# A change to a kernel

A Trainium2 kernel in raw Bass. Each change is traced through the code before it is run; then its result is given, and at the end why.

## The inputs

From the reference program:

~~~python
kernel_name = 'mk_gnn_ffn_d1_gnn_r8_1ee2d4'
~~~

The reference program's inputs, by name, type and shape:

~~~text
x: float32 [1250, 512]
src: int32 [41250]
dst: int32 [41250]
L0_gnn_wc: float32 [512, 512]
L0_gnn_wn: float32 [512, 512]
L0_gnn_bias: float32 [512]
L0_ffn_Wr: float32 [512, 8]
L0_ffn_br: float32 [8]
L0_ffn_W1: float32 [8, 512, 512]
L0_ffn_b1: float32 [8, 512]
L0_ffn_W2: float32 [8, 512, 512]
L0_ffn_b2: float32 [8, 512]
~~~

## The kernel

This version passes the check below. Parts that the changes do not touch are left out, as marked.

~~~python
import numpy as np
import concourse.bass as bass
from concourse import mybir
from contextlib import ExitStack
P = 128
H = 512
KC = H // P
N = 1250
E_EDGES = 41250
NEXP = 8
NT = -(-N // P)
LAST = N - (NT - 1) * P
NS = NT * P
# ... lines 14 to 21 left out
WC = WIN * SB
# ... lines 23 to 25 left out
ROW = H + 2
TOKT = (N - NEXP) // P + NEXP
SLOTS = TOKT * P
PAD_SRC, PAD_DST = 16384, 8192
N_PAD_EDGES = ETP * P - E_EDGES
EPS = 1e-5
# ... lines 32 to 39 stand in the diff
ACT_TILES_0 = [r for r in range(TPC) if r % 8]
BASE = [P * r // TPC - MARGIN for r in range(TPC)]
# ... lines 42 to 56 left out
T_TRI = T_ID + P
T_IOTA = T_TRI + P
# ... lines 59 to 65 stand in the diff
T_WIDE = HB * P
def tables():
    t = np.zeros((P, T_COLS + T_WIDE), np.float32)
    p = np.arange(P)
    t[:, T_ID:T_ID + P] = np.eye(P)
    t[:, T_TRI:T_TRI + P] = p[:, None] < p[None, :]
    t[:, T_IOTA:T_IOTA + WC] = np.arange(WC)
# ... lines 73 to 81 stand in the diff
    t[:, T_DIFF:T_DIFF + P] = d
    t[:, T_TRI8:T_COLS] = np.tril(np.ones((NEXP, NEXP)), -1).reshape(-1)
    t[:, T_COLS:] = np.arange(T_WIDE)
    return t
def wait_for(eng, sem, n):
    if not isinstance(n, int) or n > 0:
        eng.wait_ge(sem, n)
# ... lines 89 to 98 stand in the diff
    ALU, ACT, AX = mybir.AluOpType, mybir.ActivationFunctionType, mybir.AxisListType.X
    beta_rows = nc.dram_tensor("beta_rows", (NS, H), f32, kind="Internal").ap()
    node_rows = nc.dram_tensor("node_rows", (NS, ROW), f32, kind="Internal").ap()
    ctx = ExitStack()
    with ctx:
        def sb(name, shape, dt):
            return ctx.enter_context(nc.sbuf_tensor(name, shape, dt))
        def pb(name, shape, dt=f32):
            return ctx.enter_context(nc.psum_tensor(name, shape, dt))
        def sem(name):
# ... lines 109 to 118 left out
        with nc.sbuf_tensor("adj", [P, NT, NS], f16) as adj:
            with nc.sbuf_tensor("w_graph", [P, 2, KC, H], f32) as w_graph:
                pass
            with nc.sbuf_tensor("lhs", [P, 2, NT, P], f32r) as lhs:
                pass
        wn_sb, wc_sb = w_graph[:, 0, :, :], w_graph[:, 1, :, :]
        mid = sb("mid", [P, NT * NS // 2 + 2 * KC * H], f32)
        rows = mid[:, 0:TOKT * ROW].rearrange("p (j c) -> p j c", j=TOKT)
# ... lines 127 to 132 left out
        gather_at = mid[:, g0 + ETP:g0 + 2 * ETP].bitcast(i32)
        xrow = sb("xrow", [P, NT * ROW], f32)
        X = xrow[:, :].rearrange("p (i c) -> p i c", i=NT)
        xT = sb("xT", [P, KC * P], f32)
        y_out = xrow[:, 0:H]
        b2_b = xrow[:, NT * ROW - NEXP * H:]
        hid = sb("hid", [P, H], f32)[:, :]
        xn = sb("xn", [P, H], f32)
        bias_b = sb("bias_b", [P, H], f32)
# ... lines 142 to 148 stand in the diff
        not_top = tabs[:, T_PLACE:T_PLACE + NT * NEXP].rearrange("p (i e) -> p i e", i=NT)
        tri8 = tabs[:, T_TRI8:T_COLS].rearrange("p (e f) -> p e f", e=NEXP)
        padding = tabs[:, T_PAD:T_PAD + NT]
        diff = sb("diff", [P, P], f16)
        trib = sb("trib", [P, P], bf16)
        onesb = sb("onesb", [P, P], bf16)
        onesf = sb("onesf", [P, P], f32)
        iota16 = sb("iota16", [P, WC], f16)
        r0 = W1_LATE * KC * H
        raw = w1_sb[:, r0:r0 + 2 * 3 * P].bitcast(i32).rearrange("p (a c) -> p a c", a=2)
        rawf = w1_sb[:, r0 + 6 * P:r0 + 12 * P].rearrange("p (a c) -> p a c", a=2)
        lane = w1_sb[:, r0 + 12 * P:r0 + 12 * P + ETP].bitcast(i32)
        block_i = w1_sb[:, r0 + 16 * P:r0 + 16 * P + ETP].bitcast(i32)
        missed = w1_sb[:, r0 + 20 * P:r0 + 20 * P + ETP]
        src_i = lists[:, 0:ETP].bitcast(i32)
# ... lines 164 to 174 left out
        flag_i = sb("flag_i", [P, 1], i32)
# ... lines 176 to 180 left out
        gather_col = sb("gather_col", [P, 1], i32)
        wr_sb = sb("wr_sb", [P, KC, NEXP], f32)
        br_b = sb("br_b", [P, NEXP], f32)
        b1_rows = sb("b1_rows", [NEXP * KC, P], f32)
        b1T = sb("b1T", [P, NEXP * KC], f32)
        used = [TOKT * ROW]
        def carve(n):
            used[0] += n
            assert used[0] <= NT * NS // 2 + 2 * KC * H
# ... lines 190 to 195 stand in the diff
        tiles_to = sb("tiles_to", [P, NEXP], f32)
        first_slot = sb("first_slot", [P, NEXP], f32)
        past = carve(TOKT * NEXP).rearrange("p (j e) -> p j e", j=TOKT)
        exp_f = sb("exp_f", [P, TOKT], f32)
        exp_i = sb("exp_i", [P, TOKT], i32)
        exp_hot = carve(TOKT * NEXP).rearrange("p (j e) -> p j e", j=TOKT)
        b1_sel = sb("b1_sel", [P, TOKT, KC], f32)
        b1_col = sb("b1_col", [P, KC], f32)
# ... lines 204 to 215 stand in the diff
        bankT = pb("bankT", [P, H])
        bankB = pb("bankB", [P, H])
        bankC = pb("bankC", [P, H])
        bankR = pb("bankR", [P, H])
        names = """src_loaded dst_loaded tables_loaded small_loaded wc_loaded w1_loaded w2_loaded pad_rows_zero
            edge_pads_set iota_ready consts_ready edges_float edges_turned src_out dst_out stats_ready
            var_ready std_ready rstd_ready xn_ready bias_added xT_turned xT_ready beta_done beta_hi
# ... lines 223 to 229 stand in the diff
            b1col_ready""".split()
        S = {n: sem(n) for n in names}
        x_loaded = [sem(f"x_loaded{i}") for i in range(NT)]
        wn_loaded = [sem(f"wn_loaded{c}") for c in range(KC)]
        rows_got = [sem(f"rows_got{j}") for j in range(AHEAD)]
        def s(name):
            return S[name]
# ... lines 237 to 240 left out
        def _(sp):
            sp.dma_start(X[:, 0, 0:H], x[0:P, :]).then_inc(x_loaded[0], 16)
            sp.wait_ge(s("edge_pads_set"), 1)
            for a, (ids, loaded) in enumerate(((src, "src_loaded"), (dst, "dst_loaded"))):
# ... lines 245 to 247 left out
                full = (E_EDGES - 2 * P * P) // P
                at = (2 * P + full) * P
                sp.dma_start(raw[0:full, a, 2 * P:3 * P],
                             ids[2 * P * P:at].rearrange("(t e) -> t e", e=P)).then_inc(s(loaded), 16)
                sp.dma_start(raw[full:full + 1, a, 2 * P:2 * P + E_EDGES - at],
                             ids[at:E_EDGES].rearrange("(t e) -> t e", t=1)).then_inc(s(loaded), 16)
# ... lines 254 to 273 left out
            def store_rows():
                with sp.Fori(0, NT) as i:
                    sp.wait_ge(s("x1_kept"), i + 1)
                    sp.wait_ge(s("rows_kept"), i + 1)
                    sp.dma_start(node_rows[bass.ds(i * P, P), :],
                                 X[:, bass.ds(i, 1), :].squeeze(1)).then_inc(s("rows_stored"), 16)
# ... lines 280 to 282 left out
            with sp.Else():
                sp.wait_ge(s("lhs_ready"), 3)
                sp.dma_start(wide_iota, tab[:, T_COLS:]).then_inc(s("wide_loaded"), 16)
                def store_beta(i):
                    sp.wait_ge(s("beta_whole"), i + 1)
                    sp.dma_start(beta_rows[bass.ds(i * P, P), :], whole_beta).then_inc(s("beta_stored"), 16)
# ... lines 289 to 301 left out
        def _(pool):
            pool.dma_start(tabs[:, :], tab[:, 0:T_COLS]).then_inc(s("tables_loaded"), 16)
# ... lines 304 to 309 left out
            pool.dma_start(br_b[:, :], br.partition_broadcast(P)).then_inc(s("small_loaded"), 16)
            pool.dma_start(wr_sb[:, :, :], Wr.rearrange("(k p) n -> p k n", p=P)).then_inc(s("small_loaded"), 16)
            pool.dma_start(b1_rows[:, :], b1.rearrange("e (c p) -> (e c) p", p=P)).then_inc(s("small_loaded"), 16)
            def take_wait(took, col):
                pool.tensor_tensor(taker[:, col:col + 1], eps[:, :], eps[:, :], ALU.add).then_inc(took, 1)
            last_node, last_beta = pool.to_reg(N - 1), pool.to_reg(NS - 1)
            pool.wait_ge(s("small_loaded"), 64)
            with pool.Fori(0, NT) as i:
                pool.wait_ge(s("xn_ready"), i + 1)
                pool.tensor_tensor(X[:, bass.ds(i, 1), 0:H].squeeze(1), X[:, bass.ds(i, 1), 0:H].squeeze(1),
                                   bias_b[:, :], ALU.add).then_inc(s("bias_added"), 1)
# ... lines 321 to 324 left out
            with pool.Else():
                pool.wait_ge(s("beta_stored"), 16 * NT)
                pool.wait_ge(s("slow_lists"), 2)
                def gather(t, h):
                    wait_for(pool, s("edge_summed"), t + h * ETP)
                    pool.tensor_copy(gather_col[:, :], gather_at[:, bass.ds(t, 1)]).then_inc(s("col_ready"), 1)
# ... lines 331 to 336 left out
                for h in range(2):
                    gather(0, h)
# ... lines 339 to 348 stand in the diff
                pool.indirect_dma_start(rows[:, j, :], None, node_rows,
                                        bass.IndirectOffsetOnAxis(ap=node_i[:, j:j + 1], axis=0),
# ... lines 351 to 359 left out
            with pool.Fori(1, TOKT) as j:
                store_result(j)
        @block.scalar
        def _(act):
            def bank_evac(c, q):
                nc.scalar.activation(chunk[:, :, q * QN:(q + 1) * QN],
                                     bankA[q][:, 0:QC].rearrange("p (d s) -> p s d", s=SB), ACT.Copy,
                                     accum_out=bank_sums[:, bass.ds(c * QB + q, 1)]).then_inc(s("bank_out"), 1)
            def turned_evac(c, k):
                n = min(TURN, SB - k * TURN) * P
                act.wait_ge(s("turned"), c * ROUNDS + (k + 1))
                nc.scalar.copy(adj[:, bass.ds(c, 1), k * TURN * P:k * TURN * P + n].squeeze(1),
                               bankR[:, 0:n]).then_inc(s("turned_out"), 1)
            def widen(i, par, d0=0, d1=NT):
                nc.scalar.copy(lhs[:, par, d0:d1, :], adj[:, d0:d1, bass.ds(i * P, P)]).then_inc(s("lhs_ready"), 1)
# ... lines 375 to 390 left out
            def body(i, first=False, final=False):
# ... lines 392 to 414 left out
                nc.scalar.copy(beta[:, 0, bass.ds(i, 1), :].squeeze(1), bankB[:, :]).then_inc(s("beta_hi"), 1)
# ... lines 416 to 449 left out
            def second_norm(i):
                act.wait_ge(s("var2_ready"), i + 1)
                nc.scalar.activation(std2[:, :], mv2[:, 1:2], ACT.Sqrt, bias=eps[:, 0:1]).then_inc(s("std2_ready"), 1)
                nc.scalar.copy(X[:, bass.ds(i, 1), 0:H].squeeze(1), part[:, :]).then_inc(s("x1_kept"), 1)
                act.wait_ge(s("xn2_turned"), i + 1)
                wait_for(act, s("logits_done"), i)
# ... lines 456 to 476 left out
            act.wait_ge(s("shift_ready"), 1)
            nc.scalar.activation(expo[:, :, :], shifted[:, :, :], ACT.Exp).then_inc(s("exp_ready"), 1)
# ... lines 479 to 481 left out
            def relu(j):
                act.wait_ge(s("h_turned"), j + 1)
                act.wait_ge(s("b1col_ready"), j + 1)
                for c in range(KC):
                    last = nc.scalar.activation(hidT[:, c * P:(c + 1) * P], bankC[:, c * P:(c + 1) * P], ACT.Relu,
# ... lines 487 to 489 left out
            with act.Fori(0, TOKT - 1) as j:
# ... lines 491 to 494 left out
        def _(dve):
            V = nc.vector
            ch = Chain(dve, s("dve_pre"))
# ... lines 498 to 500 left out
            dve.wait_ge(s("stats_ready"), 1)
            V.bn_aggr(mv[:, :], stats[:, :]).then_inc(s("var_ready"), 1)
# ... lines 503 to 509 stand in the diff
            dve.wait_ge(s("rstd_ready"), 1)
            V.tensor_scalar(xn[:, :], X[:, 0, 0:H], mv[:, 0:1], rstd[:, :], ALU.subtract,
                            ALU.mult).then_inc(s("xn_ready"), 1)
# ... lines 513 to 521 left out
            V.tensor_scalar(lane_half[:, :], lane, 0.5, None, ALU.add)
            dve.wait_ge(s("dst_out"), 1)
            ch.link(V.scalar_tensor_tensor(key, dst_f, float(SB), block_i, ALU.mult, ALU.add))
            V.tensor_tensor(key, key, tabs[:, T_BASE:T_BASE + ETP], ALU.subtract).then_inc(s("iota_ready"), 1)
            dve.wait_ge(s("iota_ready"), 2)
            def add_alpha(i):
                dve.wait_ge(s("alpha_done"), i + 1)
                dve.wait_ge(s("bias_added"), i + 1)
                V.tensor_tensor(X[:, bass.ds(i, 1), 0:H].squeeze(1), X[:, bass.ds(i, 1), 0:H].squeeze(1),
                                bankC[:, :], ALU.add).then_inc(s("alpha_added"), 1)
            def body(i, first=False, second=False, final=False):
                on_act = ACT_TILES_0 if first else ACT_TILES
                for g in range(NG):
# ... lines 535 to 546 left out
                    if g == 0:
                        if first:
                            dve.wait_ge(x_loaded[1], 16)
                        if not final:
                            V.bn_stats(stats[:, :], X[:, bass.ds(i + 1, 1), 0:H].squeeze(1)).then_inc(s("stats_ready"), 1)
# ... lines 552 to 555 left out
                    if g == 3 and not final:
                        dve.wait_ge(s("std_ready"), i + 2)
                        V.reciprocal(rstd[:, :], std[:, :]).then_inc(s("rstd_ready"), 1)
                    if g == 4 and not final:
                        dve.wait_ge(s("rstd_ready"), i + 2)
                        dve.wait_ge(s("xT_turned"), i + 1)
                        V.tensor_scalar(xn[:, :], X[:, bass.ds(i + 1, 1), 0:H].squeeze(1), mv[:, 0:1], rstd[:, :],
                                        ALU.subtract, ALU.mult).then_inc(s("xn_ready"), 1)
                    if g == 7 and second:
                        ch.link(V.tensor_scalar(missed, key, float(WC), None, ALU.is_ge))
                        ch.link(V.scalar_tensor_tensor(missed, key, 0.0, missed, ALU.is_lt, ALU.add))
                        V.tensor_reduce(checks[:, 0:1], missed, AX, ALU.add).then_inc(s("iota_ready"), 1)
                    if g == 9:
                        dve.wait_ge(s("beta_hi"), i + 1)
                        V.tensor_tensor(beta[:, 1, bass.ds(i, 1), :].squeeze(1), bankB[:, :],
                                        beta[:, 0, bass.ds(i, 1), :].squeeze(1), ALU.subtract).then_inc(s("beta_rest"), 1)
            body(0, first=True)
            dve.wait_ge(x_loaded[2], 16)
            body(1, second=True)
            for i in range(3, NT):
                dve.wait_ge(x_loaded[i], 16)
            with dve.Fori(2, NT - 1) as i:
# ... lines 578 to 581 left out
            ch.link(V.tensor_reduce(count[:, :], bank_sums[:, :], AX, ALU.max))
            V.tensor_scalar(checks[:, 1:2], count[:, :], float(ADJ_EXACT), None, ALU.is_ge).then_inc(s("sums_checked"), 1)
            dve.wait_ge(s("checks_summed"), 1)
            ch.link(V.tensor_reduce(flag_f[:, :], bankB[:, 0:2], AX, ALU.add))
            V.tensor_scalar(flag_i[:, :], flag_f[:, :], float(N_PAD_EDGES), None, ALU.subtract).then_inc(s("flag_ready"), 1)
            dve.wait_ge(s("b1_turned"), 1)
            V.tensor_copy(b1T[:, :], bankC[:, 0:NEXP * KC]).then_inc(s("b1_ready"), 1)
            def second_norm(i, ch):
# ... lines 590 to 592 left out
                dve.wait_ge(s("std2_ready"), i + 1)
                ch.link(V.reciprocal(mv2[:, 1:2], std2[:, :]))
# ... lines 595 to 600 stand in the diff
                def graph_out(i, par):
                    c = Chain(dve, s("dve_fast"), i * 4)
                    Xi = X[:, bass.ds(i, 1), 0:H].squeeze(1)
                    dve.wait_ge(s("counts_done"), i + 1)
                    c.link(V.tensor_tensor(count[:, :], bankA[2 + par][:, 0:1], padding[:, bass.ds(i, 1)], ALU.add))
                    c.link(V.reciprocal(rcount[:, :], count[:, :]))
                    dve.wait_ge(s("sums_done"), i + 1)
                    wait_for(dve, s("x1_kept"), i)
                    V.scalar_tensor_tensor(part[:, :], bankA[par][:, :], rcount[:, 0:1], Xi, ALU.mult, ALU.add).then_inc(s("x1_ready"), 1)
                    dve.wait_ge(s("x1_ready"), i + 1)
                    second_norm(i, c)
# ... lines 612 to 620 stand in the diff
                    wait_for(dve, s("beta_stored"), i * 16)
                    V.tensor_tensor(whole_beta, beta[:, 0, bass.ds(i, 1), :].squeeze(1),
                                    beta[:, 1, bass.ds(i, 1), :].squeeze(1), ALU.add).then_inc(s("beta_whole"), 1)
                rejoin(0)
                with dve.Fori(1, NT) as i:
                    rejoin(i)
                V.tensor_scalar(gather_at, dst_f, float(NS - 1), None, ALU.min).then_inc(s("slow_lists"), 1)
                dve.wait_ge(s("wide_loaded"), 16)
                for h in range(2):
                    V.tensor_scalar(src_rel, src_i, float(h * T_WIDE), None, ALU.subtract).then_inc(s("slow_lists"), 1)
                    dve.wait_ge(s("slow_lists"), 2 + h)
                    def wide(t):
                        wait_for(dve, s("edge_summed"), t + h * ETP)
                        V.tensor_scalar(wide_hot, wide_iota, src_rel[:, bass.ds(t, 1)], None,
                                        ALU.is_equal).then_inc(s("wide_ready"), 1)
                    wide(0)
                    with dve.Fori(1, ETP) as t:
                        wide(t)
                    dve.wait_ge(s("edge_summed"), (h + 1) * ETP)
                    c = Chain(dve, s("dve_slow"), 2 * HB * h)
                    sums = [bankA[0], bankA[1], bankA[2], bankA[3], bankT]
                    for b in range(HB):
                        i = h * HB + b
                        c.link(V.tensor_tensor(count[:, :], bankB[:, b:b + 1], padding[:, i:i + 1], ALU.add))
                        c.link(V.reciprocal(rcount[:, :], count[:, :]))
                        V.scalar_tensor_tensor(X[:, i, 0:H], sums[b][:, :], rcount[:, 0:1], X[:, i, 0:H],
                                               ALU.mult, ALU.add).then_inc(s("slow_x1"), 1)
                dve.wait_ge(s("slow_x1"), NT)
                def block_norm(i):
                    wait_for(dve, s("x1_kept"), i)
                    wait_for(dve, s("xn2_ready"), i)
                    V.tensor_copy(part[:, :], X[:, bass.ds(i, 1), 0:H].squeeze(1)).then_inc(s("x1_ready"), 1)
                    dve.wait_ge(s("x1_ready"), i + 1)
                    second_norm(i, Chain(dve, s("dve_slow"), 4 * HB + i * 2))
# ... lines 655 to 708 stand in the diff
                                    tiles_to[:, :].unsqueeze(1).broadcast_to(ft), ALU.is_ge))
            ch.link(V.tensor_reduce(exp_f[:, :], past[:, :, :], AX, ALU.add))
            ch.link(V.tensor_scalar(exp_f[:, :], exp_f[:, :], float(NEXP - 1), None, ALU.min))
            V.tensor_copy(exp_i[:, :], exp_f[:, :]).then_inc(s("experts_ready"), 1)
            ch.link(V.tensor_tensor(exp_hot[:, :, :], iota8.unsqueeze(1).broadcast_to(ft),
                                    exp_f[:, :].unsqueeze(2).broadcast_to(ft), ALU.is_equal))
            dve.wait_ge(s("b1_ready"), 1)
            b1v = b1T[:, :].rearrange("p (e c) -> p c e", c=KC)
            assert TOKT * NEXP <= H
            for c in range(KC):
                prod = (bias_b, part)[c % 2][:, 0:TOKT * NEXP].rearrange("p (j e) -> p j e", e=NEXP)
                ch.link(V.tensor_tensor(prod, exp_hot[:, :, :], b1v[:, c:c + 1, :].broadcast_to(ft), ALU.mult))
                last = V.tensor_reduce(b1_sel[:, :, c:c + 1].squeeze(2), prod, AX, ALU.add)
            ch.link(last)
            def xs_norm(j):
                wait_for(dve, s("xs_turned"), j)
                r = rows[:, bass.ds(j, 1), :].squeeze(1)
                V.tensor_scalar(xn[:, :], r[:, 0:H], r[:, H:H + 1], r[:, H + 1:H + 2], ALU.subtract,
                                ALU.mult).then_inc(s("xs_ready"), 1)
            def h_evac(j):
                dve.wait_ge(s("h_done"), j + 1)
                V.tensor_copy(hid, bankB[:, :]).then_inc(s("h_out"), 1)
                wait_for(dve, s("hT_ready"), j)
                V.tensor_copy(b1_col[:, :], b1_sel[:, bass.ds(j, 1), :].squeeze(1)).then_inc(s("b1col_ready"), 1)
            def add_b2(j):
                e = dve.value_load(exp_i[0:1, bass.ds(j, 1)], min_val=0, max_val=NEXP - 1)
                r = rows[:, bass.ds(j, 1), 0:H].squeeze(1)
                V.scalar_tensor_tensor(r, b2_b[:, bass.ds(e * H, H)], gate_s[:, bass.ds(j, 1)], r, ALU.mult,
                                       ALU.add).then_inc(s("b2_added"), 1)
            def result(j):
# ... lines 739 to 741 left out
                r = rows[:, bass.ds(j, 1), :].squeeze(1)
                V.tensor_copy(row_at[:, :], out_i[:, bass.ds(j, 1)])
                V.scalar_tensor_tensor(y_out, bankA[0][:, :], gate_s[:, bass.ds(j, 1)], r[:, 0:H], ALU.mult,
# ... lines 745 to 755 stand in the diff
            dve.wait_ge(s("at_slots"), 2)
# ... lines 757 to 762 stand in the diff
                if first:
                    dve.wait_ge(s("b2_loaded"), 16)
# ... lines 765 to 770 left out
            with dve.Fori(AHEAD - 1, TOKT - 1) as j:
# ... lines 772 to 778 left out
        def _(pe):
            mm = nc.tensor.matmul
# ... lines 781 to 786 left out
            def turn(c, k):
                pe.wait_ge(s("bank_out"), (c + 1) * QB)
                wait_for(pe, s("turned_out"), c * ROUNDS + k)
                for b in range(k * TURN, min((k + 1) * TURN, SB)):
                    at = (b - k * TURN) * P
# ... lines 792 to 855 left out
            nc.tensor.transpose(bankC[:, 0:NEXP * KC], b1_rows[:, :], ident[0:NEXP * KC, 0:NEXP * KC]).then_inc(s("b1_turned"), 1)
            def partial(d, par=0):
                for a in range(2):
                    last = mm(bankA[par][:, :], lhs[:, par, d, :], beta[:, a, d, :], start=d == 0 and a == 0,
                              stop=True, skip_group_check=True)
# ... lines 861 to 871 left out
            mm(bankB[:, 0:2], onesf[:, :], checks[:, :], start=True, stop=True).then_inc(s("checks_summed"), 1)
# ... lines 873 to 878 left out
            def second_turn(i):
                pe.wait_ge(s("xn2_ready"), i + 1)
# ... lines 881 to 888 stand in the diff
                last.then_inc(s("logits_done"), 1)
            pe.wait_ge(s("beta_rest"), NT)
# ... lines 891 to 897 stand in the diff
                    last.then_inc(s("counts_done"), 1)
# ... lines 899 to 916 stand in the diff
                def edge(t, first=False):
                    pe.wait_ge(s("got_rows"), (t + 1) * 16)
                    pe.wait_ge(s("wide_ready"), t + 1)
                    for b in range(HB):
                        hot_b = wide_hot[:, b * P:(b + 1) * P]
                        mm(acc[b][:, :], hot_b, got_row, start=first, stop=True, skip_group_check=True)
                        last = mm(bankB[:, b:b + 1], hot_b, onesf[:, 0:1], start=first and b == 0, stop=True,
                                  skip_group_check=True)
                    last.then_inc(s("edge_summed"), 1)
                for h in range(2):
                    if h:
                        pe.wait_ge(s("slow_x1"), HB)
                    edge(h * ETP, first=True)
# ... lines 930 to 958 stand in the diff
                for c in range(KC):
                    last = nc.tensor.transpose(bankT[:, c * P:(c + 1) * P], xn[:, c * P:(c + 1) * P], ident)
                last.then_inc(s("xs_turned"), 1)
            def expert_of(j):
                return pe.value_load(exp_i[0:1, bass.ds(j, 1)], min_val=0, max_val=NEXP - 1)
            def up(j):
                e = expert_of(j)
                pe.wait_ge(s("xs_out"), j + 1)
                for c in range(KC):
                    last = mm(bankB[:, :], xT[:, c * P:(c + 1) * P], w1_sb[:, bass.ds(e * (KC * H) + c * H, H)],
                              start=c == 0, stop=c == KC - 1)
                last.then_inc(s("h_done"), 1)
            def down(j):
# ... lines 972 to 974 left out
                for c in range(KC):
                    last = mm(bankA[0][:, :], hidT[:, c * P:(c + 1) * P], w2_sb[:, bass.ds(e * (KC * H) + c * H, H)],
                              start=c == 0, stop=c == KC - 1)
                last.then_inc(s("y_done"), 1)
            def h_turn(j):
                pe.wait_ge(s("h_out"), j + 1)
                for c in range(KC):
                    last = nc.tensor.transpose(bankC[:, c * P:(c + 1) * P], hid[:, c * P:(c + 1) * P], ident)
                last.then_inc(s("h_turned"), 1)
            pe.wait_ge(s("experts_ready"), 1)
            xs_turn(0)
            pe.wait_ge(s("w1_loaded"), 16 * NEXP)
# ... lines 987 to 993 stand in the diff
            pe.wait_ge(s("w2_loaded"), 16 * NEXP)
            down(0)
            h_turn(1)
            with pe.Fori(2, TOKT - 1) as j:
# ... lines 998 to 1007 left out
def kernel(**inputs):
# ... lines 1009 to 1012 left out
    for name in _INS:
        a = np.ascontiguousarray(inputs[name])
# ... lines 1015 to 1023 left out
~~~

## The check

Each version is built for the chip and then run in the instruction-level simulator with its race detector on. The run must end, and the outputs must be finite and agree with the reference within bounds. A version can fail by a data race, a semaphore race, a deadlock, NaN or inf, wrong values, a read of memory that it has not written, or a refusal by the build. The simulator fills memory that was never written with NaN and refuses most reads of bytes that still belong to an earlier tile. The race detector takes semaphore waits and drains, with what follows from them, as order. Queue order serves between TensorE's matmuls and transposes, except in the row-tile case below; on another engine it does not order a compute instruction's write after an earlier compute instruction's read, whatever the distance. It also counts as data races, when nothing orders them, two engines on one PSUM bank and 32-partition quadrant, reads included; two matmuls from different row tiles of one tiling mode into one bank and quadrant; and two Pool instructions in which different Q7 cores both read or both write the same 16 partitions, the cores being counted from each operand's start partition. A wait on an engine's compute instruction covers its earlier compute instructions. Most reads of SBUF or PSUM bytes last written under another tensor's name are refused, padding included.

## Change 1, to the kernel above

~~~diff
--- before.py
+++ after.py
@@ -32,8 +32,8 @@
 HB = NT // 2
 TURN = 4
 ROUNDS = -(-SB // TURN)
-NPAY = 6
-POOL_HOTS = 3
+NPAY = 4
+GATE_SCALE = 8192.0
 AHEAD = 4
 ADJ_EXACT = 2048
 ACT_TILES = [r for r in range(TPC) if (r + 1) * 20 // TPC > r * 20 // TPC]
@@ -59,7 +59,7 @@
 T_BASE = T_IOTA + WC
 T_PAD = T_BASE + ETP
 T_PAY = T_PAD + NT
-T_PLACE = T_PAY + NT * NPAY
+T_PLACE = T_PAY + 2 * NT
 T_DIFF = T_PLACE + NT * NEXP
 T_TRI8 = T_DIFF + P
 T_COLS = T_TRI8 + NEXP * NEXP
@@ -73,9 +73,8 @@
     t[:, T_BASE:T_BASE + ETP] = [SB * (P * i + b) for i in range(NT) for b in BASE]
     tok = P * np.arange(NT)[None, :] + p[:, None]
     t[:, T_PAD:T_PAD + NT] = tok >= N
-    pay = np.zeros((P, NT, NPAY))
-    pay[:, :, 0], pay[:, :, 1], pay[:, :, 2] = (tok - tok % P) * (tok < N), p[:, None] * (tok < N), tok < N
-    t[:, T_PAY:T_PAY + NT * NPAY] = pay.reshape(P, -1)
+    t[:, T_PAY:T_PAY + NT] = (tok + 1) * (tok < N)
+    t[:, T_PAY + NT:T_PLACE] = (tok < N) * GATE_SCALE
     t[:, T_PLACE:T_DIFF] = (np.arange(NEXP) + NEXP - 1 + 8 * NEXP * (tok >= N)[:, :, None]).reshape(P, -1)
     d = np.eye(P) / 2 - np.eye(P, k=-1) / 2
     d[0, P - 1] = 0.5
@@ -89,10 +88,14 @@
 class Chain:
     def __init__(self, eng, sem, base=0):
         self.eng, self.sem, self.base, self.n = eng, sem, base, 0
-    def link(self, ins):
+    def mark(self, ins):
         self.n += 1
         ins.then_inc(self.sem, 1)
-        self.eng.wait_ge(self.sem, self.base + self.n)
+        return self.n
+    def need(self, n):
+        self.eng.wait_ge(self.sem, self.base + n)
+    def link(self, ins):
+        self.need(self.mark(ins))
 def build(nc, x, src, dst, wc, wn, bias, Wr, br, W1, b1, W2, b2, tab, out):
     f32, bf16, f16, i32 = mybir.dt.float32, mybir.dt.bfloat16, mybir.dt.float16, mybir.dt.int32
     f32r = mybir.dt.float32r
@@ -142,7 +145,7 @@
         part = sb("part", [P, H], f32)
         hidT = part[:, :]
         chunk = sb("chunk", [P, SB, P], f16)
-        lane_hot = chunk[:, :, :].bitcast(bf16)
+        lane_hot = chunk[:, :, :]
         tabs = sb("tabs", [P, T_COLS], f32)
         ident = tabs[:, T_ID:T_ID + P]
         iota8 = tabs[:, T_IOTA:T_IOTA + NEXP]
@@ -190,6 +193,8 @@
             return mid[:, used[0] - n:used[0]]
         logit, eqmax, shifted, expo, place = (carve(NT * NEXP).rearrange("p (i e) -> p i e", i=NT) for _ in range(5))
         hot = sb("hot", [P, NT, NEXP], bf16)
+        hot_sum = sb("hot_sum", [P, NT, NEXP], bf16)
+        token_scale = tabs[:, T_PAY + NT:T_PLACE]
         top, best, esum, slot_f = (sb(n, [P, NT], f32) for n in ("top", "best", "esum", "slot_f"))
         tiles_i = sb("tiles_i", [P, NEXP], i32)
         before = sb("before", [P, NEXP, NEXP], f32)
@@ -204,12 +209,14 @@
         row_at = sb("row_at", [P, 1], i32)
         gate = sb("gate", [P, NT], f32)
         gate_rest = sb("gate_rest", [P, NT], f32)
-        pay = sb("pay", [P, NT, NPAY], bf16)
-        slot_tile, slot_lane_f = sb("slot_tile", [P, NT], i32), sb("slot_lane_f", [P, NT], f32)
+        pay = sb("pay", [P, NT, NPAY], f16)
+        rank_tile, slot_lane = sb("rank_tile", [P, NT], i32), sb("slot_lane", [P, NT, 2], f16)
+        slot_tile = sb("slot_tile", [P, NT], f32)
         tile_hot = carve(NT * TOKT).rearrange("p (i j) -> p i j", i=NT)
-        sent = carve(NT * NPAY * TOKT // 2).bitcast(bf16).rearrange("p (i v j) -> p i v j", i=NT, v=NPAY)
+        sent = carve(NT * NPAY * TOKT // 2).bitcast(f16).rearrange("p (i v j) -> p i v j", i=NT, v=NPAY)
         got = carve(3 * TOKT).rearrange("p (v j) -> p v j", v=3)
         out_f = sb("out_f", [P, TOKT], f32)
+        empty = sb("empty", [P, TOKT], f32)
         node_i, out_i = sb("node_i", [P, TOKT], i32), sb("out_i", [P, TOKT], i32)
         gate_s = sb("gate_s", [P, TOKT], f32)
         bankA = [pb(f"bankA{q}", [P, H]) for q in range(QB)]
@@ -223,7 +230,7 @@
             beta_rest lhs_ready alpha_done alpha_added hot_ready tiles_done bank_out turned turned_out
             sums_checked checks_summed flag_ready dve_pre took took_slow counts_done sums_done x1_ready
             x1_kept dve_fast dve_slow var2_ready std2_ready xn2_ready xn2_turned xT2_ready logits_done
-            shift_ready exp_ready chosen ranked dve_route slots_ready lanes_ready experts_ready b1_ready
+            shift_ready exp_ready chosen hot_summed ranked routed dve_route lanes_ready experts_ready b1_ready
             b1_turned b2_loaded b2_added stairs_ready rows_kept rows_stored later_rows sent_ready at_slots
             nodes_ready xs_ready xs_turned xs_out h_done h_out h_turned hT_ready y_done y_ready y_stored
             beta_whole beta_stored wide_loaded slow_lists col_ready got_rows wide_ready edge_summed slow_x1
@@ -339,10 +346,6 @@
                     with pool.Fori(1, ETP) as t:
                         gather(t, h)
             pool.nop()
-            pool.wait_ge(s("slots_ready"), 1)
-            for i in range(POOL_HOTS):
-                last = pool.tensor_scalar(lane_hot[:, i, :], iota16[:, 0:P], slot_lane_f[:, i:i + 1], None, ALU.is_equal)
-            last.then_inc(s("lanes_ready"), 1)
             pool.wait_ge(s("rows_stored"), 16 * NT)
             pool.wait_ge(s("nodes_ready"), 1)
             for j in range(TOKT):
@@ -503,7 +506,8 @@
             dve.wait_ge(s("tables_loaded"), 16)
             V.tensor_copy(iota16[:, :], tabs[:, T_IOTA:T_IOTA + WC])
             V.tensor_copy(trib[:, :], tabs[:, T_TRI:T_TRI + P])
-            V.tensor_copy(pay[:, :, :], tabs[:, T_PAY:T_PAY + NT * NPAY].rearrange("p (i v) -> p i v", i=NT))
+            V.tensor_copy(pay[:, :, 0], tabs[:, T_PAY:T_PAY + NT])
+            V.memset(hot_sum[:, 0, :], 0.0).then_inc(s("hot_summed"), 1)
             V.tensor_copy(diff[:, :], tabs[:, T_DIFF:T_DIFF + P]).then_inc(s("iota_ready"), 1)
             dve.wait_ge(s("std_ready"), 1)
             V.reciprocal(rstd[:, :], std[:, :]).then_inc(s("rstd_ready"), 1)
@@ -595,6 +599,24 @@
                 wait_for(dve, s("xn2_turned"), i)
                 V.tensor_scalar(xn[:, :], part[:, :], mv2[:, 0:1], mv2[:, 1:2], ALU.subtract, ALU.mult).then_inc(s("xn2_ready"), 1)
                 V.tensor_copy(X[:, bass.ds(i, 1), H:H + 2].squeeze(1), mv2[:, :]).then_inc(s("rows_kept"), 1)
+            def choose(i):
+                c = Chain(dve, s("routed"), i * 5)
+                of = bass.ds(i, 1)
+                dve.wait_ge(s("logits_done"), i + 1)
+                mine = logit[:, of, :].squeeze(1)
+                c.link(V.tensor_tensor(mine, bankB[:, bass.ds(i * NEXP, NEXP)], br_b[:, :], ALU.add))
+                c.link(V.tensor_reduce(top[:, of], mine, AX, ALU.max))
+                at_top = eqmax[:, of, :].squeeze(1)
+                c.link(V.tensor_scalar(at_top, mine, top[:, of], None, ALU.is_equal))
+                c.link(V.scalar_tensor_tensor(place[:, of, :].squeeze(1), at_top, -float(NEXP - 1),
+                                              not_top[:, of, :].squeeze(1), ALU.mult, ALU.add))
+                c.link(V.tensor_reduce(best[:, of], place[:, of, :].squeeze(1), AX, ALU.min))
+                V.tensor_scalar(hot[:, of, :].squeeze(1), iota8, best[:, of], None, ALU.is_equal).then_inc(s("chosen"), 1)
+            def add_hot(i):
+                dve.wait_ge(s("chosen"), i + 1)
+                dve.wait_ge(s("hot_summed"), i + 1)
+                V.tensor_tensor(hot_sum[:, bass.ds(i + 1, 1), :].squeeze(1), hot_sum[:, bass.ds(i, 1), :].squeeze(1),
+                                hot[:, bass.ds(i, 1), :].squeeze(1), ALU.add).then_inc(s("hot_summed"), 1)
             dve.wait_ge(s("flag_ready"), 1)
             slow = dve.value_load(flag_i[0:1, 0:1], min_val=0, max_val=1 << 30)
             with dve.If(slow == 0):
@@ -612,9 +634,13 @@
                     assert c.n == 4
                 graph_out(0, 0)
                 graph_out(1, 1)
+                choose(0)
+                add_hot(0)
                 with dve.Fori(1, NT // 2) as m:
                     for par in range(2):
                         graph_out(m * 2 + par, par)
+                        choose(m * 2 + (par - 1))
+                        add_hot(m * 2 + (par - 1))
             with dve.Else():
                 dve.wait_ge(s("lhs_ready"), 3)
                 def rejoin(i):
@@ -655,54 +681,71 @@
                 block_norm(0)
                 with dve.Fori(1, NT) as i:
                     block_norm(i)
+                    choose(i - 1)
+                    add_hot(i - 1)
             dve.nop()
             ch = Chain(dve, s("dve_route"))
-            dve.wait_ge(s("logits_done"), NT)
             full = [P, NT, NEXP]
             def over_exp(ap):
                 return ap.unsqueeze(2).broadcast_to(full)
-            def over_tiles(ap):
-                return ap.unsqueeze(1).broadcast_to(full)
-            logits = bankB[:, 0:NT * NEXP].rearrange("p (i e) -> p i e", e=NEXP)
-            ch.link(V.tensor_tensor(logit[:, :, :], logits, over_tiles(br_b[:, :]), ALU.add))
-            ch.link(V.tensor_reduce(top[:, :], logit[:, :, :], AX, ALU.max))
+            ranks = bankC[:, 0:NT * NEXP].rearrange("p (i e) -> p i e", e=NEXP)
+            def rank_of(i0, i1):
+                picked = ch.mark(V.tensor_tensor(past[:, i0:i1, :], ranks[:, i0:i1, :], hot[:, i0:i1, :], ALU.mult))
+                ch.need(picked)
+                return ch.mark(V.tensor_reduce(slot_f[:, i0:i1], past[:, i0:i1, :], AX, ALU.add))
+            def tile_of(i0, i1):
+                return ch.mark(V.tensor_scalar(rank_tile[:, i0:i1], slot_f[:, i0:i1], P / 2 - 0.5, 1.0 / P, ALU.subtract,
+                                               ALU.mult))
+            def lane_of(i0, i1):
+                two = [P, i1 - i0, 2]
+                return ch.mark(V.scalar_tensor_tensor(slot_lane[:, i0:i1, :],
+                                                      rank_tile[:, i0:i1].unsqueeze(2).broadcast_to(two), -float(P),
+                                                      slot_f[:, i0:i1].unsqueeze(2).broadcast_to(two), ALU.mult, ALU.add))
+            def lane_hots(i0, i1):
+                n = i1 - i0
+                pairs = [P, n, P // 2, 2]
+                return V.tensor_tensor(lane_hot[:, i0:i1, :].rearrange("p i (h t) -> p i h t", t=2),
+                                       iota16[:, 0:P].rearrange("p (h t) -> p h t", t=2).unsqueeze(1).broadcast_to(pairs),
+                                       slot_lane[:, i0:i1, :].unsqueeze(2).broadcast_to(pairs), ALU.is_equal)
+            dve.wait_ge(s("ranked"), NT - 1)
+            ch.need(rank_of(0, NT - 1))
+            ch.need(tile_of(0, NT - 1))
+            ch.need(lane_of(0, NT - 1))
+            lane_hots(0, NT - 1).then_inc(s("lanes_ready"), 1)
+            choose(NT - 1)
             V.tensor_tensor(shifted[:, :, :], logit[:, :, :], over_exp(top[:, :]), ALU.subtract).then_inc(s("shift_ready"), 1)
-            ch.link(V.tensor_tensor(eqmax[:, :, :], logit[:, :, :], over_exp(top[:, :]), ALU.is_equal))
-            ch.link(V.scalar_tensor_tensor(place[:, :, :], eqmax[:, :, :], -float(NEXP - 1), not_top, ALU.mult, ALU.add))
-            ch.link(V.tensor_reduce(best[:, :], place[:, :, :], AX, ALU.min))
-            V.tensor_tensor(hot[:, :, :], over_tiles(iota8), over_exp(best[:, :]), ALU.is_equal).then_inc(s("chosen"), 1)
-            dve.wait_ge(s("exp_ready"), 1)
-            ch.link(V.tensor_reduce(esum[:, :], expo[:, :, :], AX, ALU.add))
-            ch.link(V.reciprocal(gate[:, :], esum[:, :]))
-            ch.link(V.tensor_tensor(gate[:, :], gate[:, :], pay[:, :, 2], ALU.mult))
-            dve.wait_ge(s("ranked"), 1)
-            ch.link(V.tensor_scalar(tiles_i[:, :], bankC[:, P:P + NEXP], P / 2 - 0.5, 1.0 / P, ALU.add, ALU.mult))
-            ch.link(V.tensor_tensor(before[:, :, :], tri8, tiles_i[:, :].unsqueeze(1).broadcast_to([P, NEXP, NEXP]), ALU.mult))
-            ch.link(V.tensor_reduce(first_slot[:, :], before[:, :, :], AX, ALU.add))
-            ch.link(V.scalar_tensor_tensor(place[:, :, :], over_tiles(first_slot[:, :]), float(P),
-                                           bankC[:, 0:NT * NEXP].rearrange("p (i e) -> p i e", e=NEXP), ALU.mult, ALU.add))
-            ch.link(V.tensor_tensor(place[:, :, :], place[:, :, :], hot[:, :, :], ALU.mult))
-            ch.link(V.tensor_reduce(slot_f[:, :], place[:, :, :], AX, ALU.add))
-            ch.link(V.tensor_scalar(slot_tile[:, :], slot_f[:, :], P / 2 - 0.5, 1.0 / P, ALU.subtract, ALU.mult))
-            V.scalar_tensor_tensor(slot_lane_f[:, :], slot_tile[:, :], -float(P), slot_f[:, :], ALU.mult,
-                                   ALU.add).then_inc(s("slots_ready"), 1)
-            dve.wait_ge(s("slots_ready"), 1)
+            dve.wait_ge(s("ranked"), NT)
+            tiled = ch.mark(V.tensor_scalar(tiles_i[:, :], bankC[:, P:P + NEXP], P / 2 - 0.5, 1.0 / P, ALU.add, ALU.mult))
+            ranked = rank_of(NT - 1, NT)
+            ch.need(tiled)
+            counted = ch.mark(V.tensor_tensor(before[:, :, :], tri8,
+                                              tiles_i[:, :].unsqueeze(1).broadcast_to([P, NEXP, NEXP]), ALU.mult))
+            ch.need(ranked)
+            placed = tile_of(NT - 1, NT)
+            ch.need(counted)
+            firsts = ch.mark(V.tensor_reduce(first_slot[:, :], before[:, :, :], AX, ALU.add))
+            ch.need(placed)
+            laned = lane_of(NT - 1, NT)
+            ch.need(firsts)
+            held = ch.mark(V.tensor_tensor(place[:, :, :], hot[:, :, :], first_slot[:, :].unsqueeze(1).broadcast_to(full),
+                                           ALU.mult))
+            ch.need(laned)
+            lane_hots(NT - 1, NT).then_inc(s("lanes_ready"), 1)
+            ch.need(held)
+            ch.link(V.tensor_reduce(slot_tile[:, :], place[:, :, :], AX, ALU.add))
+            ch.link(V.tensor_tensor(slot_tile[:, :], slot_tile[:, :], rank_tile[:, :], ALU.add))
             sh = [P, NT, TOKT]
-            V.tensor_tensor(tile_hot[:, :, :], tabs[:, T_IOTA:T_IOTA + TOKT].unsqueeze(1).broadcast_to(sh),
-                            slot_tile[:, :].unsqueeze(2).broadcast_to(sh), ALU.is_equal)
-            for i in range(POOL_HOTS, NT):
-                last = V.tensor_scalar(lane_hot[:, i, :], iota16[:, 0:P], slot_lane_f[:, i:i + 1], None, ALU.is_equal)
-            ch.link(last)
-            def send(v):
-                sh = [P, NT, NPAY // 2, TOKT]
-                V.tensor_tensor(sent[:, :, v:v + NPAY // 2, :], tile_hot[:, :, :].unsqueeze(2).broadcast_to(sh),
-                                pay[:, :, v:v + NPAY // 2].unsqueeze(3).broadcast_to(sh), ALU.mult).then_inc(s("sent_ready"), 1)
-            send(0)
+            ch.link(V.tensor_tensor(tile_hot[:, :, :], tabs[:, T_IOTA:T_IOTA + TOKT].unsqueeze(1).broadcast_to(sh),
+                                    slot_tile[:, :].unsqueeze(2).broadcast_to(sh), ALU.is_equal))
+            V.tensor_tensor(sent[:, :, 0, :], tile_hot[:, :, :], pay[:, :, 0].unsqueeze(2).broadcast_to(sh),
+                            ALU.mult).then_inc(s("sent_ready"), 1)
             dve.wait_ge(s("at_slots"), 1)
-            V.tensor_copy(node_i[:, :], bankC[:, 2 * P:2 * P + TOKT]).then_inc(s("nodes_ready"), 1)
+            V.tensor_scalar(node_i[:, :], bankC[:, 2 * P:2 * P + TOKT], 1.0, 0.0, ALU.subtract,
+                            ALU.max).then_inc(s("nodes_ready"), 1)
+            V.tensor_scalar(empty[:, :], bankC[:, 2 * P:2 * P + TOKT], 0.0, float(SLOTS), ALU.is_equal, ALU.mult)
             dve.wait_ge(s("nodes_ready"), 1)
-            ch.link(V.scalar_tensor_tensor(out_f[:, :], bankC[:, 2 * P + TOKT:2 * P + 2 * TOKT], -float(SLOTS), node_i[:, :], ALU.mult, ALU.add))
-            V.tensor_scalar(out_i[:, :], out_f[:, :], float(SLOTS), None, ALU.add)
+            ch.link(V.tensor_copy(out_f[:, :], node_i[:, :]))
+            V.tensor_tensor(out_i[:, :], out_f[:, :], empty[:, :], ALU.add)
             ft = [P, TOKT, NEXP]
             ch.link(V.tensor_tensor(tiles_to[:, :], first_slot[:, :], tiles_i[:, :], ALU.add))
             ch.link(V.tensor_tensor(past[:, :, :], tabs[:, T_IOTA:T_IOTA + TOKT].unsqueeze(2).broadcast_to(ft),
@@ -745,11 +788,17 @@
                                        ALU.add).then_inc(s("y_ready"), 1)
             dve.wait_ge(rows_got[0], 16)
             xs_norm(0)
-            ch.link(V.tensor_copy(pay[:, :, 3], gate[:, :]))
-            ch.link(V.tensor_tensor(gate_rest[:, :], gate[:, :], pay[:, :, 3], ALU.subtract))
-            ch.link(V.tensor_copy(pay[:, :, 4], gate_rest[:, :]))
-            ch.link(V.tensor_tensor(pay[:, :, 5], gate_rest[:, :], pay[:, :, 4], ALU.subtract))
-            send(NPAY // 2)
+            dve.wait_ge(s("exp_ready"), 1)
+            ch.link(V.tensor_reduce(esum[:, :], expo[:, :, :], AX, ALU.add))
+            ch.link(V.reciprocal(gate[:, :], esum[:, :]))
+            ch.link(V.tensor_tensor(gate[:, :], gate[:, :], token_scale, ALU.mult))
+            ch.link(V.tensor_copy(pay[:, :, 1], gate[:, :]))
+            ch.link(V.tensor_tensor(gate_rest[:, :], gate[:, :], pay[:, :, 1], ALU.subtract))
+            ch.link(V.tensor_copy(pay[:, :, 2], gate_rest[:, :]))
+            ch.link(V.tensor_tensor(pay[:, :, 3], gate_rest[:, :], pay[:, :, 2], ALU.subtract))
+            sh = [P, NT, NPAY - 1, TOKT]
+            V.tensor_tensor(sent[:, :, 1:NPAY, :], tile_hot[:, :, :].unsqueeze(2).broadcast_to(sh),
+                            pay[:, :, 1:NPAY].unsqueeze(3).broadcast_to(sh), ALU.mult).then_inc(s("sent_ready"), 1)
             dve.wait_ge(rows_got[1], 16)
             xs_norm(1)
             h_evac(0)
@@ -757,6 +806,7 @@
             ch.link(V.tensor_copy(got[:, :, :], bankR[:, 0:3 * TOKT].rearrange("p (v j) -> p v j", v=3)))
             ch.link(V.tensor_tensor(gate_s[:, :], got[:, 0, :], got[:, 1, :], ALU.add))
             ch.link(V.tensor_tensor(gate_s[:, :], gate_s[:, :], got[:, 2, :], ALU.add))
+            ch.link(V.tensor_scalar(gate_s[:, :], gate_s[:, :], 1.0 / GATE_SCALE, None, ALU.mult))
             def step(j, first=False):
                 xs_norm(j + 1)
                 h_evac(j)
@@ -881,8 +931,16 @@
                 for c in range(KC):
                     last = nc.tensor.transpose(bankT[:, c * P:(c + 1) * P], xn[:, c * P:(c + 1) * P], ident)
                 last.then_inc(s("xn2_turned"), 1)
+            def rank(i):
+                pe.wait_ge(s("chosen"), i + 1)
+                pe.wait_ge(s("hot_summed"), i + 1)
+                at = bankC[:, bass.ds(i * NEXP, NEXP)]
+                mm(at, trib[:, :], hot[:, bass.ds(i, 1), :].squeeze(1), start=True, stop=True, skip_group_check=True)
+                return mm(at, onesb[:, :], hot_sum[:, bass.ds(i, 1), :].squeeze(1), start=False, stop=True,
+                          skip_group_check=True)
             def router(i):
                 pe.wait_ge(s("xT2_ready"), i + 1)
+                wait_for(pe, s("chosen"), i)
                 for c in range(KC):
                     last = mm(bankB[:, bass.ds(i * NEXP, NEXP)], xT[:, c * P:(c + 1) * P], wr_sb[:, c, :],
                               start=c == 0, stop=c == KC - 1)
@@ -891,7 +949,7 @@
             pe.wait_ge(s("flag_ready"), 1)
             slow = pe.value_load(flag_i[0:1, 0:1], min_val=0, max_val=1 << 30)
             with pe.If(slow == 0):
-                def sums(i, par, first=False):
+                def sums(i, par, first=False, second=False):
                     for d in range(NT):
                         last = mm(bankA[2 + par][:, 0:1], adj[:, d, bass.ds(i * P, P)], onesb[:, 0:1], start=d == 0,
                                   stop=d == NT - 1, skip_group_check=True)
@@ -899,18 +957,22 @@
                     pe.wait_ge(s("lhs_ready"), i + 2)
                     for d in range(NT - 1 if first else 0, NT):
                         last = partial(d, par)
+                        if d == 2 and not first and not second:
+                            rank(i - 2).then_inc(s("ranked"), 1)
                         if d == HB and not first:
                             second_turn(i - 1)
                     last.then_inc(s("sums_done"), 1)
                     if not first:
                         router(i - 1)
                 sums(0, 0, first=True)
-                sums(1, 1)
+                pe.wait_ge(s("b1_ready"), 1)
+                sums(1, 1, second=True)
                 with pe.Fori(1, NT // 2) as m:
                     for par in range(2):
                         pe.wait_ge(s("x1_ready"), m * 2 + (par - 1))
                         sums(m * 2 + par, par)
                 second_turn(NT - 1)
+                rank(NT - 2).then_inc(s("ranked"), 1)
                 router(NT - 1)
             with pe.Else():
                 acc = [bankA[0], bankA[1], bankA[2], bankA[3], bankT]
@@ -930,29 +992,25 @@
                     with pe.Fori(1, ETP) as t:
                         edge(t + h * ETP)
                 pe.wait_ge(s("slow_x1"), NT)
-                with pe.Fori(0, NT) as i:
+                pe.wait_ge(s("b1_ready"), 1)
+                second_turn(0)
+                router(0)
+                with pe.Fori(1, NT) as i:
                     second_turn(i)
                     router(i)
+                    rank(i - 1).then_inc(s("ranked"), 1)
             pe.nop()
-            pe.wait_ge(s("chosen"), 1)
-            hv = hot[:, :, :].rearrange("p i e -> p (i e)")
-            W = NT * NEXP
-            mm(bankC[:, 0:W], trib[:, :], hv, start=True, stop=True, skip_group_check=True)
-            for k in range(1, NT):
-                mm(bankC[:, k * NEXP:W], onesb[:, :], hv[:, 0:W - k * NEXP], start=False, stop=True,
-                   skip_group_check=True)
-            for k in range(NT):
-                last = mm(bankC[:, P:P + NEXP], onesb[:, :], hv[:, k * NEXP:(k + 1) * NEXP], start=False, stop=True,
-                          skip_group_check=True)
-            last.then_inc(s("ranked"), 1)
-            pe.wait_ge(s("lanes_ready"), 1)
+            rank(NT - 1)
+            mm(bankC[:, P:P + NEXP], onesb[:, :], hot_sum[:, NT - 1, :], start=False, stop=True, skip_group_check=True)
+            mm(bankC[:, P:P + NEXP], onesb[:, :], hot[:, NT - 1, :], start=False, stop=True,
+               skip_group_check=True).then_inc(s("ranked"), 1)
             def to_slots(v, at, n):
                 for i in range(NT):
                     last = mm(at, lane_hot[:, i, :], sent[:, i, v:v + n, :].rearrange("p v j -> p (v j)"),
                               start=i == 0 and v > 0, stop=True, skip_group_check=True)
                 return last
+            pe.wait_ge(s("lanes_ready"), 2)
             pe.wait_ge(s("sent_ready"), 1)
-            to_slots(1, bankC[:, 2 * P:2 * P + 2 * TOKT], 2)
             to_slots(0, bankC[:, 2 * P:2 * P + TOKT], 1).then_inc(s("at_slots"), 1)
             def xs_turn(j):
                 pe.wait_ge(s("xs_ready"), j + 1)
@@ -987,7 +1045,7 @@
             up(0)
             xs_turn(1)
             pe.wait_ge(s("sent_ready"), 2)
-            to_slots(3, bankR[:, 0:3 * TOKT], 3).then_inc(s("at_slots"), 1)
+            to_slots(1, bankR[:, 0:3 * TOKT], NPAY - 1).then_inc(s("at_slots"), 1)
             h_turn(0)
             up(1)
             xs_turn(2)
~~~

### Trace

1. Hunks in order.
- Constants: `NPAY` 6 to 4, `POOL_HOTS` gone, `GATE_SCALE` added.
- Tables: the `T_PAY` area becomes 2*NT columns (token number plus one, then the scale).
- `Chain` gains `mark` and `need`.
- `lane_hot` stays f16 over `chunk`.
- New `hot_sum`, `token_scale`, `rank_tile`, `slot_lane`, `empty`; `slot_tile` becomes f32; `pay` and `sent` become f16.
- Semaphores: `slots_ready` out, `hot_summed` and `routed` in.
- Pool: its lane one-hots are removed.
- DVE start: `pay[:, :, 0]` copy and `hot_sum[:, 0, :]` memset.
- DVE: `choose` and `add_hot` move into the graph loops, writing `logit`, `eqmax`, `place`, `top`, `best`, `hot`, `hot_sum`.
- DVE routing: split into tiles 0..8 and tile 9, reading bankC.
- DVE gate: computed after `xs_norm(0)`, then scaled back.
- PE: `rank(i)` into bankC inside the loops, `router` waits on `chosen`, `to_slots` runs on 1 and 3 payload columns.

2. Numbers. N=1250, so NT=10, NS=1280, HB=5. TOKT = 1242//128 + 8 = 17, ROW=514, SLOTS=2176. KC=4.

3. `Chain` base in `choose`: `Chain(dve, s("routed"), i * 5)`. The links are logit, top, at_top, place, best: five. The trip i=0 waits for 1..5, i=4 for 21..25, i=9 for 46..50. The last instruction increments `chosen` instead. Counts agree.

4. `hot_summed`: the memset gives 1; `add_hot(i)` waits i+1 and makes i+2. Calls run i=0..8, reaching 10 and writing `hot_sum[:, 9, :]`. `rank(i)` waits i+1; `rank(9)` waits 10, which is met.

5. `ranked`, fast path: `if d == 2 and not first and not second` runs `rank(i - 2)` for i=2..9, eight increments; `rank(NT - 2)` gives 9; the last matmul after the If gives 10. Slow path: `rank(i - 1)` for i=1..9 gives 9. DVE waits NT-1=9, then NT=10. Both branches match.

6. Could the loops deadlock? In sums(2), `rank(0)` waits `chosen` >= 1, from `choose(0)`, which needs `logits_done` >= 1, from `router(0)` at the end of sums(1). Earlier in program order, so it is met. `router(1)` in sums(2) waits `chosen` >= 1, again `choose(0)`. Middle trip i=5: `rank(3)` waits 4, from `choose(3)` after graph_out(4), which needs `sums_done` 5 from sums(4). Met. At the end `choose(9)` needs `router(9)`, which waits `chosen` >= 9 from `choose(8)`. Met as well.

7. Accumulation bits in bankC. `rank(i)` has start=True on the first matmul: by the PSUM page of the Trainium skill this clears bits of the whole bank over its quadrants, not data. The second matmul, start=False, adds on its own 8 columns. Older ranks keep their data. After `rank(9)`, columns 128..135 have clear bits, so the first start=False write overwrites and the second adds. Columns 256..272 are written by `to_slots(0, ...)` with start False, first overwriting, then adding. bankR gets start=True at i=0. Correct.

8. Could bankC be touched by DVE and PE at once? `rank_of(0, NT - 1)` reads bankC after `ranked` 9, and `ch.need` completes it before `choose(NT - 1)`. PE's `rank(9)` waits `chosen` 10. Ordered. The b1 copy out of bankC is covered by the new `pe.wait_ge(s("b1_ready"), 1)` before the first rank. bankB: `router(i)` waits `chosen` >= i, so the read of tile i-1's logits is over before PE writes again.

9. Which bytes do the moved writes of `choose` hit? `logit, eqmax, shifted, expo, place` come from `carve`, so from `mid`, starting at `used = [TOKT * ROW]` = 17*514 = word 8738. `mid` is allocated after `adj`, `w_graph` and `lhs` leave their `with` blocks, with size `NT * NS // 2 + 2 * KC * H` = 6400 + 4096 = 10496 words. `adj` is 10*1280*2 bytes = 6400 words, and `w_graph` is 4096 words behind it. So `mid` overlays exactly these.
`lhs` starts where `w_graph` starts, at word 6400, with `[P, 2, NT, P]` f32r = 2560 words, so it occupies 6400..8959. `logit` is 8738..8817, `eqmax` 8818..8897, `shifted` 8898..8977, `place` 9058..9137. `logit` and `eqmax` lie inside `lhs`. Offset 8738-6400 = 2338 = 1280 + 1024 + 34: `logit` begins at `lhs[:, 1, 8, 34]`, and `eqmax` runs through `lhs[:, 1, 8, 114]` to `lhs[:, 1, 9, 65]`.

10. Is `lhs` dead when `choose` runs? The old code wrote `logit` after `dve.wait_ge(s("logits_done"), NT)`, behind all partials. Now the write comes in the loop. Trip m=1, par=0: DVE does graph_out(2, 0), then `choose(1)`, which waits `logits_done` >= 2, given by `router(1)` at the end of sums(2). It writes `logit[:, 1, :]` = words 8746..8753 = `lhs[:, 1, 8, 42:50]`.
PE goes on to sums(3, 1) after `pe.wait_ge(s("x1_ready"), 2)`, met by graph_out(1), before `choose(1)`. It reads `lhs[:, par, d, :]` with par=1, d=8 in `partial`. At d=2 of sums(3), `rank(1)` waits `chosen` >= 2, that is `choose(1)`, so PE's d=8 read follows that DVE write. That pair is ordered, but PE then reads overwritten bytes if ACT had widened before.

11. Correction to the ordering thought: what orders ACT's fill? `widen` writes `lhs[:, par, d0:d1, :]` and increments `lhs_ready`; PE waits `lhs_ready` >= i+2 before the partials of i. For i=3 PE must see 5 before reaching d=2, while `choose(1)` itself waits for `router(1)` in sums(2), which has seen `lhs_ready` 4. So the `lhs_ready` waits alone do not order ACT's write of tile 3 into half 1 and DVE's writes of `logit[:, 1, :]` and `eqmax[:, 1, :]`. The ACT lines around `widen` in the fast branch are omitted, but DVE waits on no `lhs_ready` there.
Whichever lands last, trouble follows: if DVE lands last, PE multiplies logits as adjacency; if ACT lands last, the choice chain may read adjacency counts.
A pair independent of ACT: PE's d=0 and d=1 do not touch these words, but `choose(2)` after graph_out(3, 1) waits `logits_done` 3, from the end of sums(3), while ACT refills half 1 for tile 5 once tile 3's sums are done. The same pair recurs each odd tile.

12. Remaining places. The gate block waits `exp_ready` before `expo` is reduced. `hot[:, 9, :]` is read after `ranked` 10, behind `chosen` 10. `node_i` takes max with 0, and `empty` sends unused slots past the end. Token numbers up to 1250 are exact in f16. No second fault appears.

13. Weighing. The counts, PSUM bits and semaphores hold. The early routing scratch in `mid` overlays the live half 1 of `lhs`. DVE writes against ACT's `widen` writes are likely a data race; the same bytes can also surface as a read under another tensor's name or as wrong sums. The race on `logit`/`eqmax` against `lhs` is expected to be met first.

Verdict before the run: it fails with a data race (chance of passing: 6 in 100).

### Result

The version read memory that it had not written, or went out of bounds.

~~~text
RuntimeError: Attempt to read data for sbuf tensor lhs (id: 13) accessed memory that's potentially conflicting with
  - mid (line 108, 
~~~

## Trying a fix

Steps 9 and 10 found it: the refused read is of `lhs` (id 13), in conflict with `mid` ("line 108", then cut). Early `logit`/`eqmax` writes land in live `lhs`. The scratch must start past word 8959; moving `used` shifts every carved buffer, `shifted` included.

~~~diff
--- before.py
+++ after.py
@@ -187,5 +187,5 @@
         b1_rows = sb("b1_rows", [NEXP * KC, P], f32)
         b1T = sb("b1T", [P, NEXP * KC], f32)
-        used = [TOKT * ROW]
+        used = [max(TOKT * ROW, NT * NS // 2 + 2 * NT * P)]
         def carve(n):
             used[0] += n
~~~

Carving now starts at word 8960, the first one behind `lhs`. The printed carves take 400 + 136 + 136 + 170 + 340 + 51 = 1233 words, ending at 10193 of 10496. Those words held `w_graph`, whose matmuls precede `flag_ready`. Risks are a left-out carve or fast-path user of that area, and a second fault in routing that the refusal hid; the counts of the trace speak against the latter. Chance of passing: 84 in 100.

The patched version passed the check.

The run confirms that starting the scratch at word 8960 removes the refusal; the patched version was not run on a chip. The patch cures the overlap and adds no wait. It gives up carving in words 8738 to 8959. "must start past word 8959" is too wide: `shifted` is first written after every partial, so moving `logit` and `eqmax` alone would do. "whose matmuls precede `flag_ready`" guesses at left-out lines.

## Why change 1 failed

The rule that decides the case is the stated check's: most reads of bytes last written under another tensor's name are refused. Before the change, `dve.wait_ge(s("logits_done"), NT)` put the first write of these carved areas after every partial.

On a chip, by the same code, PE would multiply routing numbers as adjacency, or DVE would read adjacency counts: harm (not run).

The trace in hindsight. Steps 9 and 10 found the overlap: "PE then reads overwritten bytes if ACT had widened before". The miss is the ranking in step 13, "The race on `logit`/`eqmax` against `lhs` is expected to be met first", with the refused read named only as another way for it to surface. Step 10 had already ordered the `choose(1)` write before the d=8 read through `rank(1)`. Setting that beside the stated check pointed to the refused read; an ACT write taken as unordered was put above it with no order of detection shown.

Step 11 calls its last pair "independent of ACT", yet that pair is `choose(2)` against ACT's refill, so ACT is in it. Step 1 says `lane_hot` "stays f16"; the removed line was `chunk[:, :, :].bitcast(bf16)`, so it changed to f16. The word counts in step 9 are right. The DVE and ACT race supposed in step 11 rests on the same overlap, and the patched version no longer has that overlap.

To carry over. When a write to carved scratch moves ahead of a wait that followed the last use of an overlaid buffer, compute both word ranges and find the next read under the other name. If the write is already ordered before that read, and no write under the other name is ordered between the two, weigh the ownership refusal ahead of a possible race.
